# A change to a kernel

A Trainium2 kernel in raw Bass. Each change is traced through the code before it is run; then its result is given, and at the end why.

## The inputs

The reference program's inputs, by name, type and shape:

~~~text
L0_attn_a_x: float32 [2, 512, 512]
L0_attn_a_Wqkv: float32 [512, 384]
L0_attn_a_bqkv: float32 [384]
L0_attn_a_Wo: float32 [128, 512]
L0_attn_a_bo: float32 [512]
L0_attn_b_wq: float32 [4096, 512]
L0_attn_b_wk: float32 [1024, 512]
L0_attn_b_wv: float32 [1024, 512]
L0_attn_b_wo: float32 [512, 4096]
L0_ffn_w_gate: float32 [1376, 512]
L0_ffn_w_up: float32 [1376, 512]
L0_ffn_w_down: float32 [512, 1376]
~~~

## The kernel

This version passes the check below. Parts that the changes do not touch are left out, as marked.

~~~python
from contextlib import ExitStack
import numpy as np
import concourse.bass as bass
from concourse import mybir
F32 = mybir.dt.float32
F32R = mybir.dt.float32r
ALU = mybir.AluOpType
ACT = mybir.ActivationFunctionType
AX_X = mybir.AxisListType.X
P = 128
NB = 2
SEQ = 512
TB = SEQ // P
NT = NB * TB
C = 512
CK = C // P
INTER = 1376
NI = -(-INTER // P)
HEADS, KVH = 32, 8
GH = HEADS // KVH
SYS, IMG = 35, 72
BOOST = SYS + IMG
SCALE = float(1.0 / np.sqrt(np.float32(P)))
EPS = 1e-5
LOWEST = float(np.finfo(np.float32).min)
ROUND = float(3 << 22)
TRI = [0, 1, 3, 6]
PAIRS = 10
A_PIECES = 4
F_PER = 3
B_PER = 10
F_BASE = A_PIECES
B_BASE = F_BASE + F_PER * NI
RAW = 6
B_RAW = 5
def need(eng, sem, count):
    if not (isinstance(count, int) and count <= 0):
        eng.wait_ge(sem, count)
def build(nc, x_in, weights, bqkv, bo, rope_q, rope_k, masks, out):
    with ExitStack() as ctx:
        place = [nc.sbuf_base]
        def sb(name, shape, dt=F32):
            size = int(np.prod(shape[1:])) * 4
            t = nc.alloc_sbuf_tensor_at(name, shape, dt, offset=place[0])
            place[0] += -(-size // 32) * 32
            return t
        def sem(name):
            return ctx.enter_context(nc.semaphore(name))
# ... lines 49 to 59 left out
        xn_tmp = sb("xn_tmp", [P, 2, C])
# ... lines 61 to 95 left out
        wo_hi = sb("wo_hi", [P, GH, C], F32R)
# ... lines 97 to 107 left out
        v_hi = sb("v_hi", [P, NB, TB, P], F32R)
        v_lo = sb("v_lo", [P, NB, TB, P], F32R)
        prob0 = sb("prob0", [P, GH, 3 * P])
        prob1 = sb("prob1", [P, GH, 4 * P])
        pt_hi = sb("pt_hi", [P, 2, 512], F32R)
        pt_lo = sb("pt_lo", [P, 2, 512], F32R)
        o_hi = sb("o_hi", [P, GH, P], F32R)
        o_lo = sb("o_lo", [P, GH, P], F32R)
        rq_cos = sb("rq_cos", [P, 2, 512])
        rq_sin = sb("rq_sin", [P, 2, 512])
        rk_cos = sb("rk_cos", [P, TB, P])
        rk_sin = sb("rk_sin", [P, TB, P])
        k2_tmp = sb("k2_tmp", [P, P])
        tab_q = sb("tab_q", [P, 2, SEQ])
        tab_k = sb("tab_k", [P, 2, TB, P])
# ... lines 123 to 131 left out
        bank = [ctx.enter_context(nc.psum_tensor(f"bank{i}", [P, 512], F32)) for i in range(8)]
# ... lines 133 to 140 left out
        hi_done = sem("hi_done")
        lo_done = sem("lo_done")
# ... lines 143 to 156 left out
        kv_done, kv_rot, kv_rope, kt_done, kh_done, k2_scaled, k2_round, k_done, vh_done, v_done = (
            sem(n) for n in ("kv_done", "kv_rot", "kv_rope", "kt_done", "kh_done", "k2_scaled",
                             "k2_round", "k_done", "vh_done", "v_done"))
        k1_zero = sem("k1_zero")
        q_done, q_read, q_sum, q_hi, q_lo = (
            sem(n) for n in ("q_done", "q_read", "q_sum", "q_hi", "q_lo"))
        s_done, s_scaled, min_done, exp_done, rec_done, norm_done = (
            sem(n) for n in ("s_done", "s_scaled", "min_done", "exp_done", "rec_done", "norm_done"))
        pt_done, pth_done, ptl_done, o_done, oh_done, ol_done, y_done, y_res = (
            sem(n) for n in ("pt_done", "pth_done", "ptl_done", "o_done", "oh_done", "ol_done",
                             "y_done", "y_res"))
        lo_f = [A_PIECES, A_PIECES + 2 * NI + B_PER * KVH]
        lo_b = A_PIECES + 2 * NI
# ... lines 170 to 188 left out
            def load(s, piece, slot, sem_):
                w = before(s)
                if w:
                    sp.wait_ge(*w)
                sp.dma_start(raw[:, slot, :], weights[piece]).then_inc(sem_, 16)
            for s in range(A_PIECES):
                load(s, s, s, ld_a[s])
            def ffn(n):
                base = F_BASE if n == 0 else B_BASE + B_PER * KVH
                def chunk(i):
                    for j in range(F_PER):
                        load(base + F_PER * i + j, F_BASE + F_PER * i + j, F_PER * (i % 2) + j,
                             ld_f[n][F_PER * (i % 2) + j])
                chunk(0)
                chunk(1)
                with sp.Fori(1, NI // 2) as p:
                    for par in range(2):
                        i = 2 * p + par
                        for j in range(F_PER):
                            if j == 2:
                                sp.wait_ge(wd_done, NI * n + i - 1)
                            else:
                                sp.wait_ge(lo_done, lo_f[n] + 2 * i - 4 + j + 1)
                            sp.dma_start(raw[:, F_PER * par + j, :], weights[F_BASE + F_PER * i + j])\
                              .then_inc(ld_f[n][F_PER * par + j], 16)
                chunk(NI - 1)
# ... lines 215 to 227 left out
            sp.wait_ge(stored, 16 * NT)
        def unit_order(b, first, last, group_first, group_last):
            fill = {
                (0, 0): [("kv", 1, 0)], (0, 1): [("y", -1, 2)], (0, 2): [("kv", 1, 1)],
                (0, 3): [("kv", 1, 2)],
                (1, 0): [("kv", 1, 3), ("kv_out", 1, 0)], (1, 1): [("y", -1, 3)],
                (1, 2): [("q", 1, (0, 0))], (1, 3): [("kt", 1, 0), ("q", 1, (0, 1))],
                (2, 0): [("q", 1, (1, 0))], (2, 1): [("q", 1, (1, 1))], (2, 2): [("y", 0, 0)],
                (2, 3): [("q", 1, (2, 0))],
                (3, 0): [("q", 1, (2, 1))], (3, 1): [("y", 0, 1)], (3, 2): [("q", 1, (3, 0))],
                (3, 3): [("q", 1, (3, 1))],
            }
            if b == 0:
                if not group_first:
                    for i, at in enumerate(((1, 1), (1, 2), (1, 3), (2, 0))):
                        fill[at].append(("w", 0, 6 + i))
                if not group_last:
                    fill[(2, 1)].append(("w", 2, 0))
                    fill[(2, 3)].append(("w", 2, 1))
            elif not group_last:
                for i in range(4):
                    fill[(0, i)].append(("w", 1, 2 + i))
            order = []
            for k in range(TB):
                back, tile = (0, k - 1) if k else (-1, TB - 1)
                for h in range(GH):
                    order.append(("s", 0, (k, h)))
                    order += fill[(k, h)]
                    if 1 <= h <= tile + 1:
                        order.append(("pv", back, (tile, h - 1)))
                    if (k, h) == (1, 0):
                        order.append(("pv", -1, (TB - 1, TB - 1)))
                    if h <= tile:
                        order.append(("t", back, (tile, h)))
            keep = []
            for what, d, arg in order:
                if d == -1 and first:
                    continue
                if d == 1 and last and what != "w":
                    continue
                keep.append((what, d, arg))
            return keep
        FIRST_UNIT = [("kv", 0, t) for t in range(TB)] + [("kv_out", 0, 0)] \
            + [("q", 0, (0, 0)), ("q", 0, (0, 1)), ("kt", 0, 0)] \
            + [("q", 0, (h, half)) for h in range(1, GH) for half in range(2)]
        LAST_TURN = [("s_end", 0, 0), ("t", 0, (3, 0)), ("y", 0, 2), ("t", 0, (3, 1)),
                     ("pv", 0, (3, 0)), ("pv", 0, (3, 1)), ("t", 0, (3, 2)), ("t", 0, (3, 3)),
                     ("pv", 0, (3, 2)), ("pv", 0, (3, 3)), ("y", 0, 3)]
        def walk(eng, run):
            for what, _, arg in FIRST_UNIT:
                run(what, 0, 0, arg, (True, False))
            def group(g, group_first=False, group_last=False):
                for b in range(NB):
                    first, last = group_first and b == 0, group_last and b == 1
                    for what, d, arg in unit_order(b, first, last, group_first, group_last):
                        if what == "w":
                            run(what, g + (1 if arg < 6 else 0), 0, arg, (first, last))
                        else:
                            run(what, g + (b + d) // NB, (b + d) % NB, arg, (first, last))
            group(0, group_first=True)
            with eng.Fori(1, KVH - 1) as g:
                group(g)
            group(KVH - 1, group_last=True)
            for what, _, arg in LAST_TURN:
                run(what, KVH - 1, NB - 1, arg, (False, True))
        def w_parts(j):
            if j < 2:
                return tuple(w[:, 2 * j:2 * j + 2, :].rearrange("p c d -> p (c d)") for w in (wkv_hi, wkv_lo))
            if j < 6:
                return tuple(w[:, j - 2].rearrange("p c d -> p (c d)") for w in (wq_hi, wq_lo))
            return wo_hi[:, j - 6, :], wo_lo[:, j - 6, :]
        def gu_part(w, par, j):
            return w[:, par, j].rearrange("p c d -> p (c d)")
        def a_part(w, j):
            return w[:, j].rearrange("p c d -> p (c d)")
        f_steps = NB * NI + NT
        @block.gpsimd
        def _(pool):
            pool.memset(ident[:], 0.0).then_inc(ident_set, 1)
            pool.memset(mhalf[:], -0.5).then_inc(ident_set, 1)
            pool.wait_ge(ident_set, 2)
            pool.affine_select(out=ident[:], in_=ident[:], compare_op=ALU.not_equal, fill=1.0, base=0,
                               pattern=[[-1, P]], channel_multiplier=1).then_inc(ident_ready, 1)
            def split_lo(count, slot, hi, lo):
                pool.wait_ge(hi_done, count)
                pool.tensor_tensor(lo, raw[:, slot, :], hi.bitcast(F32), ALU.subtract)\
                    .then_inc(lo_done, 1)
            def norm(n):
                for t in range(NT):
                    pool.wait_ge(ln_eps, NT * n + t + 1)
                    pool.tensor_tensor(rstd[:, t, :], vare[:, t, :], mhalf[:], ALU.pow)\
                        .then_inc(ln_rstd, 1)
            def signs(count, slot):
                pool.wait_ge(f_vald, count)
                pool.tensor_tensor(f_val[:, slot, :], f_val[:, slot, :], f_sgn[:, slot, :], ALU.mult)\
                    .then_inc(f_sgd, 1)
            def ffn(n):
                def gu_lo(i, par):
                    for j in range(2):
                        split_lo(lo_f[n] + 2 * i + j + 1, F_PER * par + j,
                                 gu_part(wgu_hi, par, j), gu_part(wgu_lo, par, j))
                def chunk(i, par, last=False):
                    if not last:
                        gu_lo(i + 1, 1 - par)
                    for b in range(NB):
                        signs(f_steps * n + NB * i + b + 1, b)
                gu_lo(0, 0)
                norm(1 + 2 * n)
                chunk(0, 0)
                chunk(1, 1)
                with pool.Fori(1, NI // 2) as p:
                    for par in range(2):
                        chunk(2 * p + par, par)
                chunk(NI - 1, 0, last=True)
                for t in range(NT):
                    signs(f_steps * n + NB * NI + t + 1, t % 2)
            def run(what, g, b, arg, flags):
                u = NB * g + b
                if what == "w":
                    split_lo(lo_b + B_PER * g + arg + 1, arg % B_RAW, *w_parts(arg))
                elif what == "kv_out":
                    pool.wait_ge(kv_rot, u + 1)
                    pool.tensor_tensor(rk_cos[:], rk_cos[:], rk_sin[:], ALU.add).then_inc(kv_rope, 1)
                elif what == "q" and arg[1] == 1:
                    h = arg[0]
                    pool.wait_ge(q_read, GH * u + h + 1)
                    pool.tensor_tensor(rq_cos[:, h % 2, :], rq_cos[:, h % 2, :], rq_sin[:, h % 2, :],
                                       ALU.add).then_inc(q_sum, 1)
                    pool.wait_ge(q_hi, GH * u + h + 1)
                    pool.tensor_tensor(qT_lo[:, b, h, :], rq_cos[:, h % 2, :],
                                       qT_hi[:, b, h, :].bitcast(F32), ALU.subtract).then_inc(q_lo, 1)
            norm(0)
            for j in range(A_PIECES):
                split_lo(j + 1, j, a_part(aw_hi, j), a_part(aw_lo, j))
            pool.wait_ge(small_in, 32)
            for t in range(NT):
                pool.wait_ge(a_res, t + 1)
                pool.tensor_tensor(x[:, t, :], x[:, t, :], a_bo[:], ALU.add).then_inc(a_bod, 1)
            ffn(0)
            for j in range(B_PER):
# ... lines 368 to 372 left out
        def _(act):
# ... lines 374 to 378 left out
            def split_hi(slot, ready, count, hi):
                act.wait_ge(ready, count)
                act.activation(hi, raw[:, slot, :], ACT.Copy).then_inc(hi_done, 1)
            def norm(n):
                for t in range(NT):
                    act.wait_ge(ln_tr, NT * n + t + 1)
                    act.activation(xn_hi[:, :, P * t:P * t + P],
                                   bank[6 + t % 2][:].rearrange("p (c q) -> p c q", c=CK), ACT.Copy)\
                       .then_inc(ln_hi, 1)
# ... lines 388 to 416 left out
            def magnitude(slot, src, scale):
                act.activation(f_abs[:, slot, :], src, ACT.Abs, scale=scale).then_inc(f_absd, 1)
                act.activation(f_sgn[:, slot, :], src, ACT.Sign).then_inc(f_sgnd, 1)
            def ffn(n):
                def gu_hi(i, par):
                    loads = i // 2 + 1 if isinstance(i, int) else None
                    for j in range(2):
                        count = 16 * loads if loads is not None else (i - par) * 8 + 16
                        split_hi(F_PER * par + j, ld_f[n][F_PER * par + j], count, gu_part(wgu_hi, par, j))
                def chunk(i, par, last=False):
                    done = NB * NI * n + NB * i
                    for b in range(NB):
                        act.wait_ge(f_gate, done + b + 1)
                        act.activation(f_sil[:, b, :], bank[2 * b][:], ACT.Silu, scale=1.0 / 128.0)\
                           .then_inc(f_silu, 1)
                        if b == 0 and not last:
                            need(act, f_up, done)
                            gu_hi(i + 1, 1 - par)
                        need(act, f_sgd, f_steps * n + NB * i + b - 1)
                        act.wait_ge(f_zd, done + b + 1)
                        magnitude(b, f_z[:, b, :], 1.0)
                if n:
                    act.wait_ge(y_res, TB * NB * KVH)
                gu_hi(0, 0)
                norm(1 + 2 * n)
                chunk(0, 0)
                chunk(1, 1)
                with act.Fori(1, NI // 2) as p:
                    for par in range(2):
                        chunk(2 * p + par, par)
                chunk(NI - 1, 0, last=True)
                for t in range(NT):
                    act.wait_ge(f_sgd, f_steps * n + NB * NI + t - 1)
                    act.wait_ge(f_y, NT * n + t + 1)
                    magnitude(t % 2, bank[4 + t % 2][:], 128.0)
            def normalize(c, k, h):
                w = P * (k + 1)
                act.wait_ge(rec_done, c + 1)
                act.activation(prob[k % 2][:, h, 0:w], prob[k % 2][:, h, 0:w], ACT.Copy,
                               scale=rec[:, k, h:h + 1]).then_inc(norm_done, 1)
            def run(what, g, b, arg, flags):
                u = NB * g + b
                if what == "w":
                    if arg < 6:
                        if arg < 2:
                            need(act, kv_done, 2 * u)
                        else:
                            need(act, q_done, GH * (u - 1) + arg - 1)
                    else:
                        need(act, y_done, TB * u)
                    split_hi(arg % B_RAW, ld_b[arg % B_RAW], 32 * g + 16 * (arg // B_RAW + 1),
                             w_parts(arg)[0])
                elif what == "kv_out":
                    need(act, o_done, TB * (u - 1) if not isinstance(u, int) or u > 1 else 0)
                    for half in range(2):
                        act.wait_ge(kv_done, 2 * u + half + 1)
                        act.activation(v_hi[:, b, 2 * half:2 * half + 2, :],
                                       bank[half][:].rearrange("p (t n) -> p t n", t=2)[:, :, P:2 * P],
                                       ACT.Copy).then_inc(vh_done, 1)
                elif what == "kt":
                    act.wait_ge(kt_done, u + 1)
                    act.activation(k1_hi[:, b, 0:P], bank[2][:, 0:P], ACT.Copy)
                    act.activation(k2_hi[:, b, P:SEQ], bank[2][:, P:SEQ], ACT.Copy).then_inc(kh_done, 1)
                elif what == "q" and arg[1] == 1:
                    h = arg[0]
                    act.wait_ge(q_sum, GH * u + h + 1)
                    act.activation(qT_hi[:, b, h, :], rq_cos[:, h % 2, :], ACT.Copy).then_inc(q_hi, 1)
                elif what == "s":
                    k, h = arg
                    c = 16 * u + GH * k + h
                    if not (flags[0] and k == 0 and h == 0):
                        normalize(c - 1, k if h else (k - 1) % TB, (h - 1) % GH)
                    w = P * (k + 1)
                    act.wait_ge(min_done, c + 1)
                    act.activation(prob[k % 2][:, h, 0:w], prob[k % 2][:, h, 0:w], ACT.Exp,
                                   bias=nmax[:, k, h:h + 1], scale=-1.0, accum_out=esum[:, k, h:h + 1])\
                       .then_inc(exp_done, 1)
                elif what == "s_end":
                    normalize(16 * u + 15, TB - 1, GH - 1)
                elif what == "t":
                    j = PAIRS * u + TRI[arg[0]] + arg[1]
                    par = (TRI[arg[0]] + arg[1]) % 2
                    act.wait_ge(pt_done, j + 1)
                    act.activation(pt_hi[:, par, :], bank[5 + par][:], ACT.Copy).then_inc(pth_done, 1)
                elif what == "pv" and arg[0] == arg[1]:
                    act.wait_ge(o_done, TB * u + arg[0] + 1)
                    act.activation(o_hi[:].rearrange("p h q -> p (h q)"), bank[7][:], ACT.Copy)\
                       .then_inc(oh_done, 1)
            ffn(0)
            act.wait_ge(f_res, NT)
            act.dma_start(tab_q[:], rope_q).then_inc(table_in, 16)
            act.dma_start(tab_k[:], rope_k).then_inc(table_in, 16)
            act.dma_start(tab_m[:], masks).then_inc(table_in, 16)
            for j in range(B_PER):
# ... lines 511 to 515 left out
        def _(dve):
            def norm(n, x_ready):
                def tile(t):
                    x_ready(t)
                    dve.bn_stats(stats[:, t, :], x[:, t, :]).then_inc(ln_stat, 1)
                    dve.wait_ge(ln_stat, NT * n + t + 1)
                    dve.bn_aggr(mv[:, t, :], stats[:, t, :]).then_inc(ln_aggr, 1)
                    dve.wait_ge(ln_aggr, NT * n + t + 1)
                    dve.tensor_scalar(vare[:, t, :], mv[:, t, 1:2], EPS, None, ALU.add).then_inc(ln_eps, 1)
                def center(t):
                    dve.wait_ge(ln_rstd, NT * n + t + 1)
                    need(dve, ln_tr, NT * n + t - 1)
                    dve.tensor_scalar(xn_tmp[:, t % 2, :], x[:, t, :], mv[:, t, 0:1], rstd[:, t, 0:1],
                                      ALU.subtract, ALU.mult).then_inc(ln_xn, 1)
                def lo(t):
                    dve.wait_ge(ln_hi, NT * n + t + 1)
                    dve.tensor_tensor(xn_lo[:, :, P * t:P * t + P],
                                      bank[6 + t % 2][:].rearrange("p (c q) -> p c q", c=CK),
                                      xn_hi[:, :, P * t:P * t + P].bitcast(F32), ALU.subtract)\
                       .then_inc(ln_lo, 1)
                for t in range(NT + 3):
                    if t < NT:
                        tile(t)
                    if 1 <= t < NT + 1:
                        center(t - 1)
                    if t >= 3:
                        lo(t - 3)
# ... lines 543 to 590 left out
            def ffn(n):
                def down_split(i, par):
                    count = 16 * (i // 2 + 1) if isinstance(i, int) else (i - par) * 8 + 16
                    dve.wait_ge(ld_f[n][F_PER * par + 2], count)
                    dve.tensor_scalar(wd_hi[:, i, :], raw[:, F_PER * par + 2, :], 1.0, None, ALU.mult)\
                       .then_inc(wd_h, 1)
                    dve.wait_ge(wd_h, NI * n + i + 1)
                    dve.tensor_tensor(wd_lo[:, i, :], raw[:, F_PER * par + 2, :],
                                      wd_hi[:, i, :].bitcast(F32), ALU.subtract).then_inc(wd_done, 1)
                def quantized(i, b):
                    dve.wait_ge(f_sgd, f_steps * n + NB * i + b + 1)
                    dve.tensor_scalar(inner[:, i, b, :], f_val[:, b, :], 127.0, None, ALU.min)\
                       .then_inc(f_qd, 1)
                def chunk(i, par):
                    for b in range(NB):
                        done = NB * NI * n + NB * i + b
                        dve.wait_ge(f_silu, done + 1)
                        dve.wait_ge(f_up, done + 1)
                        dve.tensor_tensor(f_z[:, b, :], bank[2 * b + 1][:], f_sil[:, b, :], ALU.mult)\
                           .then_inc(f_zd, 1)
                        if b == 0:
                            if not (isinstance(i, int) and i == 0):
                                quantized(i - 1, 1)
                            down_split(i, par)
                        else:
                            quantized(i, 0)
                        truncate(f_steps * n + NB * i + b + 1, b)
                chunk(0, 0)
                chunk(1, 1)
                with dve.Fori(1, NI // 2) as p:
                    for par in range(2):
                        chunk(2 * p + par, par)
                chunk(NI - 1, 0)
                quantized(NI - 1, 1)
                def add(t):
                    dve.wait_ge(f_sgd, f_steps * n + NB * NI + t + 1)
                    dve.scalar_tensor_tensor(out=x[:, t, :], in0=f_val[:, t % 2, :], scalar=127.0,
                                             in1=x[:, t, :], op0=ALU.min, op1=ALU.add).then_inc(f_res, 1)
                for t in range(NT + 1):
                    if t:
                        add(t - 1)
                    if t < NT:
                        truncate(f_steps * n + NB * NI + t + 1, t % 2)
            def run(what, g, b, arg, flags):
                u = NB * g + b
                if what == "kv_out":
                    for half in range(2):
                        ps = bank[half][:].rearrange("p (t n) -> p t n", t=2)
                        ts = slice(2 * half, 2 * half + 2)
                        dve.wait_ge(vh_done, 2 * u + half + 1)
                        if half == 0:
                            need(dve, kt_done, u)
                        dve.tensor_tensor(rk_cos[:, ts, :], ps[:, :, 0:P], tab_k[:, 0, ts, :], ALU.mult)
                        dve.tensor_tensor(rk_sin[:, ts, 0:P // 2], ps[:, :, P // 2:P],
                                          tab_k[:, 1, ts, 0:P // 2], ALU.mult)
                        r = dve.tensor_tensor(rk_sin[:, ts, P // 2:P], ps[:, :, 0:P // 2],
                                              tab_k[:, 1, ts, P // 2:P], ALU.mult)
                    r.then_inc(kv_rot, 1)
                    for half in range(2):
                        ts = slice(2 * half, 2 * half + 2)
                        r = dve.tensor_tensor(v_lo[:, b, ts, :],
                                              bank[half][:].rearrange("p (t n) -> p t n", t=2)[:, :, P:2 * P],
                                              v_hi[:, b, ts, :].bitcast(F32), ALU.subtract)
                    r.then_inc(v_done, 1)
                elif what == "kt":
                    dve.wait_ge(kh_done, u + 1)
                    dve.tensor_tensor(k2_tmp[:], bank[2][:, 0:P], colscale, ALU.mult).then_inc(k2_scaled, 1)
                    dve.tensor_tensor(k1_lo[:, b, 0:P], bank[2][:, 0:P], k1_hi[:, b, 0:P].bitcast(F32),
                                      ALU.subtract)
# ... lines 660 to 664 left out
                    dve.tensor_tensor(k2_lo[:, b, 0:P], k2_tmp[:], k2_hi[:, b, 0:P].bitcast(F32),
                                      ALU.subtract).then_inc(k_done, 1)
                elif what == "q" and arg[1] == 1:
                    h = arg[0]
# ... lines 669 to 674 left out
                    dve.tensor_tensor(rq_sin[half:P, h % 2, :], ps[0:half, :], tab_q[0:half, 1, :],
                                      ALU.mult).then_inc(q_read, 1)
                elif what == "s":
                    k, h = arg
# ... lines 679 to 683 left out
                    if k == 0:
                        dve.tensor_tensor(p_out, src, rowscale, ALU.mult).then_inc(s_scaled, 1)
                        dve.wait_ge(s_scaled, GH * u + h + 1)
                        src = p_out
                    if not (flags[0] and k == 0 and h == 0):
                        sums(c - 1, k if h else (k - 1) % TB, (h - 1) % GH)
                    dve.tensor_tensor_reduce(p_out, src, causal[:, 512 - w:512], -SCALE, -LOWEST,
                                             ALU.add, ALU.min, nmax[:, k, h:h + 1]).then_inc(min_done, 1)
                elif what == "s_end":
                    sums(16 * u + 15, TB - 1, GH - 1)
                elif what == "t":
                    j = PAIRS * u + TRI[arg[0]] + arg[1]
                    par = (TRI[arg[0]] + arg[1]) % 2
                    dve.wait_ge(pth_done, j + 1)
                    dve.tensor_tensor(pt_lo[:, par, :], bank[5 + par][:], pt_hi[:, par, :].bitcast(F32),
                                      ALU.subtract).then_inc(ptl_done, 1)
                elif what == "pv" and arg[0] == arg[1]:
                    dve.wait_ge(oh_done, TB * u + arg[0] + 1)
                    dve.tensor_tensor(o_lo[:].rearrange("p h q -> p (h q)"), bank[7][:],
                                      o_hi[:].rearrange("p h q -> p (h q)").bitcast(F32),
                                      ALU.subtract).then_inc(ol_done, 1)
                elif what == "y":
                    dve.wait_ge(y_done, TB * u + arg + 1)
                    t = TB * b + arg
                    dve.tensor_tensor(x[:, t, :], bank[Y_BANK[arg]][:], x[:, t, :], ALU.add)\
                       .then_inc(y_res, 1)
            def sums(c, k, h):
                dve.wait_ge(exp_done, c + 1)
                dve.reciprocal(rec[:, k, h:h + 1], esum[:, k, h:h + 1]).then_inc(rec_done, 1)
# ... lines 713 to 718 left out
            walk(dve, run)
            norm(3, lambda t: dve.wait_ge(y_res, TB * (NB * (KVH - 1) + t // TB) + t % TB + 1))
            ffn(1)
        @block.tensor
        def _(pe):
            def product(out_ap, terms, start=True, stop=True):
                n = len(terms)
                for i, (s_hi, s_lo, m_hi, m_lo) in enumerate(terms):
                    pe.matmul(out_ap, s_lo, m_hi, start=start and i == 0, stop=False)
                    pe.matmul(out_ap, s_hi, m_lo, start=False, stop=False)
                    r = pe.matmul(out_ap, s_hi, m_hi, start=False, stop=stop and i == n - 1)
                return r
            def norm(n):
                for t in range(NT):
                    pe.wait_ge(ln_xn, NT * n + t + 1)
                    need(pe, ln_lo, NT * n + t - 1)
                    for c in range(CK):
                        r = pe.transpose(bank[6 + t % 2][:, P * c:P * c + P],
                                         xn_tmp[:, t % 2, P * c:P * c + P], ident[:])
                    r.then_inc(ln_tr, 1)
# ... lines 739 to 791 left out
            def ffn(n):
                def chunk(i, par):
                    for b in range(NB):
                        cols = slice(SEQ * b, SEQ * b + SEQ)
                        done = NB * NI * n + NB * i + b
                        if b == 0:
                            pe.wait_ge(lo_done, lo_f[n] + 2 * i + 2)
                        need(pe, f_zd, done - 1)
                        for j in range(2):
                            product(bank[2 * b + j][:],
                                    [(wgu_hi[:, par, j, c, :], wgu_lo[:, par, j, c, :], xn_hi[:, c, cols],
                                      xn_lo[:, c, cols]) for c in range(CK)])\
                                .then_inc((f_gate, f_up)[j], 1)
                norm(1 + 2 * n)
                pe.wait_ge(ln_lo, NT * (2 + 2 * n))
                chunk(0, 0)
                chunk(1, 1)
                with pe.Fori(1, NI // 2) as p:
                    for par in range(2):
                        chunk(2 * p + par, par)
                chunk(NI - 1, 0)
                pe.wait_ge(wd_done, NI * (n + 1))
                for t in range(NT):
                    b, q = t // TB, slice(P * (t % TB), P * (t % TB) + P)
                    pe.wait_ge(f_qd, NB * NI * (n + 1) - 1 + b)
                    if t > 1:
                        pe.wait_ge(f_sgnd, f_steps * n + NB * NI + t - 1)
                    for i in range(NI):
                        pe.matmul(bank[4 + t % 2][:], inner[:, i, b, q], wd_lo[:, i, :], start=i == 0,
                                  stop=False)
                        r = pe.matmul(bank[4 + t % 2][:], inner[:, i, b, q], wd_hi[:, i, :], start=False,
                                      stop=i == NI - 1)
                    r.then_inc(f_y, 1)
            def run(what, g, b, arg, flags):
# ... lines 826 to 828 left out
                if what == "kv":
                    t = arg
                    if t == 0:
                        pe.wait_ge(lo_done, lo_b + B_PER * g + 2)
                    if t in (0, 2) and not (isinstance(u, int) and u < 2):
                        pe.wait_ge(y_res, TB * (u - 2) + t // 2 + 1)
                    tok = slice(SEQ * b + P * t, SEQ * b + P * t + P)
                    r = product(bank[t // 2][:, 2 * P * (t % 2):2 * P * (t % 2) + 2 * P],
                                [(xn_hi[:, c, tok], xn_lo[:, c, tok], wkv_hi[:, c, :], wkv_lo[:, c, :])
                                 for c in range(CK)])
                    if t % 2:
                        r.then_inc(kv_done, 1)
                elif what == "q":
                    h, half = arg
                    if half == 0:
                        pe.wait_ge(lo_done, lo_b + B_PER * g + 3 + h)
                        if h < 2:
                            pe.wait_ge(v_done, u + 1)
                        elif h == 2:
                            pe.wait_ge(k_done, u + 1)
                        else:
                            pe.wait_ge(q_read, GH * u + 3)
                    cols = slice(SEQ * b, SEQ * b + SEQ)
                    r = product(bank[Q_BANK[h]][:],
                                [(wq_hi[:, h, c, :], wq_lo[:, h, c, :], xn_hi[:, c, cols], xn_lo[:, c, cols])
# ... lines 854 to 856 left out
                elif what == "kt":
                    pe.wait_ge(kv_rope, u + 1)
                    if not (isinstance(u, int) and u < 2):
                        pe.wait_ge(y_res, TB * (u - 1))
                    for t in range(TB):
                        r = pe.transpose(bank[2][:, P * t:P * t + P], rk_cos[:, t, :], ident[:])
                    r.then_inc(kt_done, 1)
                elif what == "s":
                    k, h = arg
# ... lines 866 to 876 left out
                elif what == "t":
# ... lines 878 to 882 left out
                    for h in range(GH):
                        r = pe.transpose(bank[5 + par][:, P * h:P * h + P],
                                         prob[k % 2][:, h, P * kt:P * kt + P], ident[:])
                    r.then_inc(pt_done, 1)
                elif what == "pv":
                    k, kt = arg
                    par = (TRI[k] + kt) % 2
                    pe.wait_ge(ptl_done, PAIRS * u + TRI[k] + kt + 1)
                    if kt == 0:
                        need(pe, ol_done, TB * u + k)
                    r = product(bank[7][:], [(v_hi[:, b, kt, :], v_lo[:, b, kt, :], pt_hi[:, par, :],
                                              pt_lo[:, par, :])], start=kt == 0, stop=kt == k)
                    if kt == k:
                        r.then_inc(o_done, 1)
                elif what == "y":
                    k = arg
                    pe.wait_ge(ol_done, TB * u + k + 1)
                    if k == 0:
                        pe.wait_ge(lo_done, lo_b + B_PER * g + B_PER)
                    if last and k < 2:
                        pe.wait_ge(y_res, TB * u)
                    elif k == 0:
                        pe.wait_ge(q_read, GH * (u + 1) + 1)
                    elif k == 1:
                        pe.wait_ge(q_read, GH * (u + 1) + 2)
                    elif k == 2:
                        if not last:
                            pe.wait_ge(q_read, GH * (u + 1) + 4)
                    else:
                        pe.wait_ge(y_res, TB * u + 3)
                    product(bank[Y_BANK[k]][:], [(o_hi[:, h, :], o_lo[:, h, :], wo_hi[:, h, :],
                                                  wo_lo[:, h, :]) for h in range(GH)]).then_inc(y_done, 1)
            ffn(0)
            norm(2)
            pe.wait_ge(ln_lo, 3 * NT)
            pe.wait_ge(k1_zero, 2 * NB)
            walk(pe, run)
            ffn(1)
Q_BANK = [0, 1, 2, 2]
Y_BANK = [0, 1, 2, 2]
def tables():
    inv = (np.float32(1.0) / np.float32(10000.0) ** (np.arange(0, P, 2, dtype=np.float32) / np.float32(P)))
    ang = np.arange(SEQ, dtype=np.float32)[:, None] * inv[None, :].astype(np.float32)
    emb = np.concatenate([ang, ang], axis=1)
    cos, sin = np.cos(emb).astype(np.float32), np.sin(emb).astype(np.float32)
    signed = np.concatenate([-sin[:, :P // 2], sin[:, P // 2:]], axis=1)
    swapped = np.concatenate([signed[:, P // 2:], signed[:, :P // 2]], axis=1)
    rope_q = np.ascontiguousarray(np.stack([cos.T, swapped.T], axis=1))
    rope_k = np.stack([cos, signed]).reshape(2, TB, P, P).transpose(2, 0, 1, 3)
    q, k = np.arange(P)[:, None], np.arange(P)[None, :]
    causal = np.zeros((P, 4 * P), np.float32)
    causal[:, 3 * P:] = np.where(q >= k, 0.0, LOWEST)
    keys = np.where(k < SYS, 0.5, np.where(k < BOOST, 1.5, 1.0))
    rows = np.where(q >= BOOST, keys, 1.0)
    masks = np.concatenate([causal, rows, np.broadcast_to(keys, (P, P))], axis=1)
    return rope_q, np.ascontiguousarray(rope_k), np.ascontiguousarray(masks.astype(np.float32))
def kernel(**inputs):
# ... lines 940 to 943 left out
    def columns(w, n):
        return w.reshape(CK, P, n, P).transpose(2, 1, 0, 3).reshape(n, P, CK * P)
# ... lines 946 to 949 left out
    kv = np.stack([a["attn_b_wk"].reshape(KVH, P, C), a["attn_b_wv"].reshape(KVH, P, C)], axis=1)
    kv = kv.reshape(KVH, 2, P, 2, 2, P).transpose(0, 3, 5, 4, 1, 2).reshape(KVH, 2, P, C)
# ... lines 952 to 964 left out
    args = [nc.dram_tensor(n, v.shape, mybir.dt.from_np(v.dtype), kind="ExternalInput").ap()
            for n, v in arrays.items()]
    out = nc.dram_tensor("out", a["attn_a_x"].shape, F32, kind="ExternalOutput").ap()
# ... lines 968 to 970 left out
~~~

## The check

Each version is built for the chip and then run in the instruction-level simulator with its race detector on. The run must end, and the outputs must be finite and agree with the reference within bounds. A version can fail by a data race, a semaphore race, a deadlock, NaN or inf, wrong values, a read of memory that it has not written, or a refusal by the build. The simulator fills memory that was never written with NaN and refuses most reads of bytes that still belong to an earlier tile.

## Change 1, to the kernel above

~~~diff
--- before.py
+++ after.py
@@ -111,12 +111,12 @@
         prob1 = sb("prob1", [P, GH, 4 * P])
         pt_hi = sb("pt_hi", [P, 2, 512], F32R)
         pt_lo = sb("pt_lo", [P, 2, 512], F32R)
-        o_hi = sb("o_hi", [P, GH, P], F32R)
-        o_lo = sb("o_lo", [P, GH, P], F32R)
+        o_hi = sb("o_hi", [P, 2, GH, P], F32R)
+        o_lo = sb("o_lo", [P, 2, GH, P], F32R)
         rq_cos = sb("rq_cos", [P, 2, 512])
         rq_sin = sb("rq_sin", [P, 2, 512])
-        rk_cos = sb("rk_cos", [P, TB, P])
-        rk_sin = sb("rk_sin", [P, TB, P])
+        rk_cos = xn_tmp[:, 0, :].rearrange("p (t d) -> p t d", t=TB)
+        rk_sin = xn_tmp[:, 1, :].rearrange("p (t d) -> p t d", t=TB)
         k2_tmp = sb("k2_tmp", [P, P])
         tab_q = sb("tab_q", [P, 2, SEQ])
         tab_k = sb("tab_k", [P, 2, TB, P])
@@ -162,8 +162,9 @@
             sem(n) for n in ("q_done", "q_read", "q_sum", "q_hi", "q_lo"))
         s_done, s_scaled, min_done, exp_done, rec_done, norm_done = (
             sem(n) for n in ("s_done", "s_scaled", "min_done", "exp_done", "rec_done", "norm_done"))
-        pt_done, pth_done, ptl_done, o_done, oh_done, ol_done, y_done, y_res = (
-            sem(n) for n in ("pt_done", "pth_done", "ptl_done", "o_done", "oh_done", "ol_done",
+        pv_done = sem("pv_done")
+        pt_done, pth_done, ptl_done, oh_done, ol_done, y_done, y_res = (
+            sem(n) for n in ("pt_done", "pth_done", "ptl_done", "oh_done", "ol_done",
                              "y_done", "y_res"))
         lo_f = [A_PIECES, A_PIECES + 2 * NI + B_PER * KVH]
         lo_b = A_PIECES + 2 * NI
@@ -228,18 +229,26 @@
             sp.wait_ge(stored, 16 * NT)
         def unit_order(b, first, last, group_first, group_last):
             fill = {
-                (0, 0): [("kv", 1, 0)], (0, 1): [("y", -1, 2)], (0, 2): [("kv", 1, 1)],
-                (0, 3): [("kv", 1, 2)],
-                (1, 0): [("kv", 1, 3), ("kv_out", 1, 0)], (1, 1): [("y", -1, 3)],
-                (1, 2): [("q", 1, (0, 0))], (1, 3): [("kt", 1, 0), ("q", 1, (0, 1))],
-                (2, 0): [("q", 1, (1, 0))], (2, 1): [("q", 1, (1, 1))], (2, 2): [("y", 0, 0)],
-                (2, 3): [("q", 1, (2, 0))],
-                (3, 0): [("q", 1, (2, 1))], (3, 1): [("y", 0, 1)], (3, 2): [("q", 1, (3, 0))],
+                (0, 0): [("q_out", 0, 3), ("kv", 1, 0)],
+                (0, 1): [("y", -1, 2)],
+                (0, 2): [("kv", 1, 1)],
+                (0, 3): [("kv", 1, 2), ("kv_out", 1, 0)],
+                (1, 0): [("kv", 1, 3)],
+                (1, 1): [("q", 1, (0, 0))],
+                (1, 2): [("q", 1, (0, 1)), ("kv_out", 1, 1)],
+                (1, 3): [("y", -1, 3)],
+                (2, 0): [("q", 1, (1, 0)), ("kt", 1, 0), ("q_out", 1, 0)],
+                (2, 1): [("q", 1, (1, 1))],
+                (2, 2): [("q", 1, (2, 0))],
+                (2, 3): [("y", 0, 0), ("q_out", 1, 1)],
+                (3, 0): [("q", 1, (2, 1))],
+                (3, 1): [("y", 0, 1)],
+                (3, 2): [("q", 1, (3, 0)), ("q_out", 1, 2)],
                 (3, 3): [("q", 1, (3, 1))],
             }
             if b == 0:
                 if not group_first:
-                    for i, at in enumerate(((1, 1), (1, 2), (1, 3), (2, 0))):
+                    for i, at in enumerate(((1, 3), (2, 0), (2, 1), (2, 2))):
                         fill[at].append(("w", 0, 6 + i))
                 if not group_last:
                     fill[(2, 1)].append(("w", 2, 0))
@@ -247,18 +256,23 @@
             elif not group_last:
                 for i in range(4):
                     fill[(0, i)].append(("w", 1, 2 + i))
+            turn_at, use_at = {}, {}
+            for back in (-1, 0):
+                for tile in range(TB):
+                    for kt in range(tile + 1):
+                        at = 4 * TB * back + GH * (tile + 1) + kt + 1
+                        for when, table in ((at, turn_at), (at + 1, use_at)):
+                            if 0 <= when < 4 * TB:
+                                table[divmod(when, GH)] = (back, (tile, kt))
             order = []
             for k in range(TB):
-                back, tile = (0, k - 1) if k else (-1, TB - 1)
                 for h in range(GH):
                     order.append(("s", 0, (k, h)))
                     order += fill[(k, h)]
-                    if 1 <= h <= tile + 1:
-                        order.append(("pv", back, (tile, h - 1)))
-                    if (k, h) == (1, 0):
-                        order.append(("pv", -1, (TB - 1, TB - 1)))
-                    if h <= tile:
-                        order.append(("t", back, (tile, h)))
+                    if (k, h) in use_at:
+                        order.append(("pv", *use_at[(k, h)]))
+                    if (k, h) in turn_at:
+                        order.append(("t", *turn_at[(k, h)]))
             keep = []
             for what, d, arg in order:
                 if d == -1 and first:
@@ -267,11 +281,12 @@
                     continue
                 keep.append((what, d, arg))
             return keep
-        FIRST_UNIT = [("kv", 0, t) for t in range(TB)] + [("kv_out", 0, 0)] \
+        FIRST_UNIT = [("kv", 0, t) for t in range(TB)] + [("kv_out", 0, 0), ("kv_out", 0, 1)] \
             + [("q", 0, (0, 0)), ("q", 0, (0, 1)), ("kt", 0, 0)] \
-            + [("q", 0, (h, half)) for h in range(1, GH) for half in range(2)]
-        LAST_TURN = [("s_end", 0, 0), ("t", 0, (3, 0)), ("y", 0, 2), ("t", 0, (3, 1)),
-                     ("pv", 0, (3, 0)), ("pv", 0, (3, 1)), ("t", 0, (3, 2)), ("t", 0, (3, 3)),
+            + [("q", 0, (1, 0)), ("q", 0, (1, 1)), ("q_out", 0, 0), ("q", 0, (2, 0)), ("q", 0, (2, 1)),
+               ("q_out", 0, 1), ("q", 0, (3, 0)), ("q", 0, (3, 1)), ("q_out", 0, 2)]
+        LAST_TURN = [("s_end", 0, 0), ("pv", 0, (2, 2)), ("t", 0, (3, 0)), ("t", 0, (3, 1)), ("y", 0, 2),
+                     ("pv", 0, (3, 0)), ("t", 0, (3, 2)), ("pv", 0, (3, 1)), ("t", 0, (3, 3)),
                      ("pv", 0, (3, 2)), ("pv", 0, (3, 3)), ("y", 0, 3)]
         def walk(eng, run):
             for what, _, arg in FIRST_UNIT:
@@ -345,14 +360,16 @@
                 u = NB * g + b
                 if what == "w":
                     split_lo(lo_b + B_PER * g + arg + 1, arg % B_RAW, *w_parts(arg))
-                elif what == "kv_out":
-                    pool.wait_ge(kv_rot, u + 1)
-                    pool.tensor_tensor(rk_cos[:], rk_cos[:], rk_sin[:], ALU.add).then_inc(kv_rope, 1)
+                elif what == "kv_out" and arg == 1:
+                    pool.wait_ge(kv_rot, 2 * u + 2)
+                    pool.tensor_tensor(rk_cos, rk_cos, rk_sin, ALU.add).then_inc(kv_rope, 1)
                 elif what == "q" and arg[1] == 1:
                     h = arg[0]
                     pool.wait_ge(q_read, GH * u + h + 1)
                     pool.tensor_tensor(rq_cos[:, h % 2, :], rq_cos[:, h % 2, :], rq_sin[:, h % 2, :],
                                        ALU.add).then_inc(q_sum, 1)
+                elif what == "q_out":
+                    h = arg
                     pool.wait_ge(q_hi, GH * u + h + 1)
                     pool.tensor_tensor(qT_lo[:, b, h, :], rq_cos[:, h % 2, :],
                                        qT_hi[:, b, h, :].bitcast(F32), ALU.subtract).then_inc(q_lo, 1)
@@ -467,18 +484,19 @@
                     split_hi(arg % B_RAW, ld_b[arg % B_RAW], 32 * g + 16 * (arg // B_RAW + 1),
                              w_parts(arg)[0])
                 elif what == "kv_out":
-                    need(act, o_done, TB * (u - 1) if not isinstance(u, int) or u > 1 else 0)
-                    for half in range(2):
-                        act.wait_ge(kv_done, 2 * u + half + 1)
-                        act.activation(v_hi[:, b, 2 * half:2 * half + 2, :],
-                                       bank[half][:].rearrange("p (t n) -> p t n", t=2)[:, :, P:2 * P],
-                                       ACT.Copy).then_inc(vh_done, 1)
+                    half = arg
+                    act.wait_ge(kv_done, 2 * u + half + 1)
+                    if not (isinstance(u, int) and u < 2):
+                        act.wait_ge(pv_done, PAIRS * (u - 2) + TRI[3] + 2 * half + 2)
+                    act.activation(v_hi[:, b, 2 * half:2 * half + 2, :],
+                                   bank[half][:].rearrange("p (t n) -> p t n", t=2)[:, :, P:2 * P],
+                                   ACT.Copy).then_inc(vh_done, 1)
                 elif what == "kt":
                     act.wait_ge(kt_done, u + 1)
                     act.activation(k1_hi[:, b, 0:P], bank[2][:, 0:P], ACT.Copy)
                     act.activation(k2_hi[:, b, P:SEQ], bank[2][:, P:SEQ], ACT.Copy).then_inc(kh_done, 1)
-                elif what == "q" and arg[1] == 1:
-                    h = arg[0]
+                elif what == "q_out":
+                    h = arg
                     act.wait_ge(q_sum, GH * u + h + 1)
                     act.activation(qT_hi[:, b, h, :], rq_cos[:, h % 2, :], ACT.Copy).then_inc(q_hi, 1)
                 elif what == "s":
@@ -499,8 +517,8 @@
                     act.wait_ge(pt_done, j + 1)
                     act.activation(pt_hi[:, par, :], bank[5 + par][:], ACT.Copy).then_inc(pth_done, 1)
                 elif what == "pv" and arg[0] == arg[1]:
-                    act.wait_ge(o_done, TB * u + arg[0] + 1)
-                    act.activation(o_hi[:].rearrange("p h q -> p (h q)"), bank[7][:], ACT.Copy)\
+                    act.wait_ge(pv_done, PAIRS * u + TRI[arg[0]] + arg[0] + 1)
+                    act.activation(o_hi[:, arg[0] % 2].rearrange("p h q -> p (h q)"), bank[7][:], ACT.Copy)\
                        .then_inc(oh_done, 1)
             ffn(0)
             act.wait_ge(f_res, NT)
@@ -634,24 +652,19 @@
             def run(what, g, b, arg, flags):
                 u = NB * g + b
                 if what == "kv_out":
-                    for half in range(2):
-                        ps = bank[half][:].rearrange("p (t n) -> p t n", t=2)
-                        ts = slice(2 * half, 2 * half + 2)
-                        dve.wait_ge(vh_done, 2 * u + half + 1)
-                        if half == 0:
-                            need(dve, kt_done, u)
-                        dve.tensor_tensor(rk_cos[:, ts, :], ps[:, :, 0:P], tab_k[:, 0, ts, :], ALU.mult)
-                        dve.tensor_tensor(rk_sin[:, ts, 0:P // 2], ps[:, :, P // 2:P],
-                                          tab_k[:, 1, ts, 0:P // 2], ALU.mult)
-                        r = dve.tensor_tensor(rk_sin[:, ts, P // 2:P], ps[:, :, 0:P // 2],
-                                              tab_k[:, 1, ts, P // 2:P], ALU.mult)
-                    r.then_inc(kv_rot, 1)
-                    for half in range(2):
-                        ts = slice(2 * half, 2 * half + 2)
-                        r = dve.tensor_tensor(v_lo[:, b, ts, :],
-                                              bank[half][:].rearrange("p (t n) -> p t n", t=2)[:, :, P:2 * P],
-                                              v_hi[:, b, ts, :].bitcast(F32), ALU.subtract)
-                    r.then_inc(v_done, 1)
+                    half = arg
+                    ps = bank[half][:].rearrange("p (t n) -> p t n", t=2)
+                    ts = slice(2 * half, 2 * half + 2)
+                    dve.wait_ge(vh_done, 2 * u + half + 1)
+                    if half == 0:
+                        need(dve, kt_done, u)
+                    dve.tensor_tensor(rk_cos[:, ts, :], ps[:, :, 0:P], tab_k[:, 0, ts, :], ALU.mult)
+                    dve.tensor_tensor(rk_sin[:, ts, 0:P // 2], ps[:, :, P // 2:P],
+                                      tab_k[:, 1, ts, 0:P // 2], ALU.mult)
+                    dve.tensor_tensor(rk_sin[:, ts, P // 2:P], ps[:, :, 0:P // 2],
+                                      tab_k[:, 1, ts, P // 2:P], ALU.mult).then_inc(kv_rot, 1)
+                    dve.tensor_tensor(v_lo[:, b, ts, :], ps[:, :, P:2 * P],
+                                      v_hi[:, b, ts, :].bitcast(F32), ALU.subtract).then_inc(v_done, 1)
                 elif what == "kt":
                     dve.wait_ge(kh_done, u + 1)
                     dve.tensor_tensor(k2_tmp[:], bank[2][:, 0:P], colscale, ALU.mult).then_inc(k2_scaled, 1)
@@ -699,8 +712,8 @@
                                       ALU.subtract).then_inc(ptl_done, 1)
                 elif what == "pv" and arg[0] == arg[1]:
                     dve.wait_ge(oh_done, TB * u + arg[0] + 1)
-                    dve.tensor_tensor(o_lo[:].rearrange("p h q -> p (h q)"), bank[7][:],
-                                      o_hi[:].rearrange("p h q -> p (h q)").bitcast(F32),
+                    dve.tensor_tensor(o_lo[:, arg[0] % 2].rearrange("p h q -> p (h q)"), bank[7][:],
+                                      o_hi[:, arg[0] % 2].rearrange("p h q -> p (h q)").bitcast(F32),
                                       ALU.subtract).then_inc(ol_done, 1)
                 elif what == "y":
                     dve.wait_ge(y_done, TB * u + arg + 1)
@@ -830,8 +843,10 @@
                     t = arg
                     if t == 0:
                         pe.wait_ge(lo_done, lo_b + B_PER * g + 2)
-                    if t in (0, 2) and not (isinstance(u, int) and u < 2):
-                        pe.wait_ge(y_res, TB * (u - 2) + t // 2 + 1)
+                    if t == 0 and not (isinstance(u, int) and u < 2):
+                        pe.wait_ge(y_res, TB * (u - 2) + 1)
+                    if t == 2:
+                        need(pe, q_read, GH * u)
                     tok = slice(SEQ * b + P * t, SEQ * b + P * t + P)
                     r = product(bank[t // 2][:, 2 * P * (t % 2):2 * P * (t % 2) + 2 * P],
                                 [(xn_hi[:, c, tok], xn_lo[:, c, tok], wkv_hi[:, c, :], wkv_lo[:, c, :])
@@ -843,11 +858,13 @@
                     if half == 0:
                         pe.wait_ge(lo_done, lo_b + B_PER * g + 3 + h)
                         if h < 2:
-                            pe.wait_ge(v_done, u + 1)
+                            pe.wait_ge(v_done, 2 * u + h + 1)
                         elif h == 2:
                             pe.wait_ge(k_done, u + 1)
+                        elif isinstance(u, int) and u == 0:
+                            pe.wait_ge(q_read, 2)
                         else:
-                            pe.wait_ge(q_read, GH * u + 3)
+                            pe.wait_ge(y_res, TB * (u - 1) + 2)
                     cols = slice(SEQ * b, SEQ * b + SEQ)
                     r = product(bank[Q_BANK[h]][:],
                                 [(wq_hi[:, h, c, :], wq_lo[:, h, c, :], xn_hi[:, c, cols], xn_lo[:, c, cols])
@@ -858,6 +875,8 @@
                     pe.wait_ge(kv_rope, u + 1)
                     if not (isinstance(u, int) and u < 2):
                         pe.wait_ge(y_res, TB * (u - 1))
+                    elif u == 1:
+                        pe.wait_ge(q_read, 3)
                     for t in range(TB):
                         r = pe.transpose(bank[2][:, P * t:P * t + P], rk_cos[:, t, :], ident[:])
                     r.then_inc(kt_done, 1)
@@ -892,12 +911,11 @@
                         need(pe, ol_done, TB * u + k)
                     r = product(bank[7][:], [(v_hi[:, b, kt, :], v_lo[:, b, kt, :], pt_hi[:, par, :],
                                               pt_lo[:, par, :])], start=kt == 0, stop=kt == k)
-                    if kt == k:
-                        r.then_inc(o_done, 1)
+                    r.then_inc(pv_done, 1)
                 elif what == "y":
                     k = arg
                     pe.wait_ge(ol_done, TB * u + k + 1)
-                    if k == 0:
+                    if k == 0 and b == 0:
                         pe.wait_ge(lo_done, lo_b + B_PER * g + B_PER)
                     if last and k < 2:
                         pe.wait_ge(y_res, TB * u)
@@ -907,10 +925,10 @@
                         pe.wait_ge(q_read, GH * (u + 1) + 2)
                     elif k == 2:
                         if not last:
-                            pe.wait_ge(q_read, GH * (u + 1) + 4)
+                            pe.wait_ge(q_read, GH * (u + 1) + 3)
                     else:
                         pe.wait_ge(y_res, TB * u + 3)
-                    product(bank[Y_BANK[k]][:], [(o_hi[:, h, :], o_lo[:, h, :], wo_hi[:, h, :],
+                    product(bank[Y_BANK[k]][:], [(o_hi[:, k % 2, h, :], o_lo[:, k % 2, h, :], wo_hi[:, h, :],
                                                   wo_lo[:, h, :]) for h in range(GH)]).then_inc(y_done, 1)
             ffn(0)
             norm(2)
@@ -918,7 +936,7 @@
             pe.wait_ge(k1_zero, 2 * NB)
             walk(pe, run)
             ffn(1)
-Q_BANK = [0, 1, 2, 2]
+Q_BANK = [0, 1, 2, 1]
 Y_BANK = [0, 1, 2, 2]
 def tables():
     inv = (np.float32(1.0) / np.float32(10000.0) ** (np.arange(0, P, 2, dtype=np.float32) / np.float32(P)))
~~~

### Trace

1. The hunks, in order.
   - `o_hi`, `o_lo` become [P, 2, GH, P]; `rk_cos`, `rk_sin` become views of `xn_tmp`.
   - `o_done` gives way to `pv_done`, counted per pair.
   - `fill` is rewritten: `kv_out` by halves, new `q_out`, and pieces 6..9 of "w" move to (1,3), (2,0), (2,1), (2,2).
   - `turn_at`/`use_at` place "t" and "pv"; `FIRST_UNIT` and `LAST_TURN` change.
   - Pool: `kv_rot` 2u+2, `q_out`. ACT: `kv_out` waits on `pv_done`, `q_out`, `o_hi` slot.
   - DVE: halves, with `kv_rot` and `v_done` counted twice a unit.
   - PE: waits of kv, q, kt and y; `pv_done` on every pair; `Q_BANK` [0,1,2,1].

2. Space and aliasing. `o_hi` and `o_lo` grow 2048 bytes each, and the two rk buffers release 2048 each, so the total is level. `xn_tmp[:, 0, :]` has 512 columns, which is TB*P. Does `norm(2)` still use it when `kv_out` writes? DVE ends that norm with `lo(7)` behind `ln_hi`, which follows `ln_tr`, so the transposes have finished. `norm(3)` comes after DVE's last "kt", which waited `kh_done`. Both ends are ordered.

3. `rk_cos` between units. Half 0 waits `need(dve, kt_done, u)`; half 1 is later on DVE's FIFO. Pool's sum waits `kv_rot` 2u+2, and kt waits `kv_rope`. The scratch chain is closed.

4. Can ACT's `v_hi` write meet a reader from two units earlier? For preparing unit v in unit v-1, half 0 waits `PAIRS*(v-2)+6+2`, meaning pairs (3,0) and (3,1). Pair (3,1) of the earlier unit has at = -16+16+1+1 = 2 and use 3, so its "t" is at (0,2) and its "pv" at (0,3). ACT's `kv_out` at (0,3) follows its own part of that "t", and PE needs nothing later from ACT. Half 1 waits ten pairs; (3,3) is used at slot 5 = (1,1), before (1,2). There is neither an overlap nor a cycle.

5. Banks 0 to 2, by unit v.
   - kv 0 waits y 0 of v-2 (bank 0); kv 2 waits `q_read` 4v, covering head 3 of v-1 in bank 1.
   - q 0 waits `v_done` 2v+1, q 1 waits 2v+2, q 2 waits `k_done`. q 3 waits `y_res` 4(v-1)+2, that is y 1; at v = 0 it waits `q_read` 2.
   - kt waits y 3 of v-2, or `q_read` 3 at v = 1. y 2 waits `q_read` 4(u+1)+3.
   - In the last unit y 1 waits `y_res` 60, and DVE's read of q 3 lies before that increment on its FIFO. Each bank changes hands behind a wait.

6. Turn tables. Tile 0 pairs at 5, used 6; tile 1 at 9, 10, used 10, 11; tile 2 at 13..15, used 14..16; tile 3 at 17..20, used 18..21. (3,3) is transposed at (1,0) of the next unit, after "s" (1,0). Does that "s" overwrite it? The score writes `prob1` columns 0:256 and the transpose reads 384:512, so they are disjoint. Slot `o_hi[0]` is rewritten for tile 2 after y 0 at (2,3), and `o_hi[1]` for tile 3 after y 1 at (3,1). PE issues each rewriting pv after that y, and the Trainium skill's TensorE page states matmuls complete in program order, so `pv_done` covers the read.

7. `q_out`. Head 2 reuses `rq_cos` slot 0 after `q_out` 0 at (2,0), and head 3 reuses slot 1 after `q_out` 1 at (2,3). `q_out` 3 at the next (0,0) precedes "s" (0,3). DVE's slot-reuse wait is among the left-out lines. Nothing printed makes a cycle.

8. The "w" order. For b = 0 in groups 1..6 both branches run:
   `enumerate(((1, 3), (2, 0), (2, 1), (2, 2)))` appends 6, 7, 8, 9, and then `fill[(2, 1)].append(("w", 2, 0))` and `fill[(2, 3)].append(("w", 2, 1))`.
   Walked in slot order this gives 6, 7, 8, next group's 0, then 9, then next group's 1. Before the change 9 sat at (2,0), ahead of next 0. Piece 9 and next 0 have changed places.

9. Do the counts survive? Set g = 1 and L = `lo_b`. After piece 8, both `hi_done` and `lo_done` stand at L+19. ACT converts next 0, giving `hi_done` L+20, and piece 9 gives L+21. Pool reaches next 0 first and waits `lo_b + B_PER * g + arg + 1` with g = 2, arg = 0: L+21. It therefore stays until ACT's piece 9 at (2,2).
   Could that hang? Between, ACT needs "s" (2,2) and its neighbours. These depend on PE and DVE; pool has already issued `q_sum` for head 1 at (2,1) and `q_lo` for head 0 at (2,0). Printed lines show no need for a later pool result, so ACT arrives and pool goes on.

10. Pool then subtracts next 0 and raises `lo_done` to L+20. Only afterwards does it execute piece 9, writing `wo_lo[:, 3, :]` and reading raw slot 9 % 5 = 4, raising `lo_done` to L+21. PE at (2,3) runs y 0 of unit 2 with
   `pe.wait_ge(lo_done, lo_b + B_PER * g + B_PER)`, which is L+20. That wait is met by next 0's increment. The product then reads `wo_lo[:, h, :]` for h = 0..3, including row 3.

11. Is piece 9's write ordered with that read by another path? y 0 also waits `ol_done` 4u+1 (DVE) and `q_read` 4(u+1)+1 (DVE, head 0 of the next unit). Neither needs pool past (2,1). PE's q (2,0) at (2,2) waits `lo_done` L+15 and `k_done`. "s" (2,3) depends on scores, which pool does not touch. `q_out` 1 at (2,3) comes after y 0 in the list and PE does not wait for it there. No printed edge remains. `wo_hi[:, 3, :]` is safe: pool's wait for L+21 on `hi_done` follows ACT's write, and L+20 on `lo_done` follows that wait. Of the two, only `wo_lo` row 3 is exposed, in each of groups 1..6.

12. `lo_done` has one incrementing engine and `hi_done` another, each FIFO, so no wait is met by competing increments. The SP refill of raw slot 4 may have the same off-by-one against piece 9's raw read, but `before` and its loop are left out.

13. Weighing. Bank handovers, aliases and the new turn tables hold. The exchanged order of piece 9 and next 0 leaves y 0's weight wait one subtraction short, on any schedule; wrong values would follow only if timing exposed it, while the ordering gap itself is permanent. A race on `wo_lo[:, 3, :]` between pool and PE in group 1 is forecast.

Verdict before the run: it fails with a data race (chance of passing: 5 in 100).

### Result

The version failed with a data race.

~~~text
RaceCondition: Single-core race (core 0)
READ(wo_lo_90) without proper synchronization with prior op WRITE(wo_lo_90) which is Pool instruction #148, but this READ is only synchronized with Pool instructions through #147.
Prior Instruction I-775 :  PL TensorTensor wait:S[hi_done]>=R[Pool_tmp_772] out=[dt.float32r@wo_lo_90_set+1536:[[2048, 128], [1, 512]]] in=[dt.float32@raw_53_set+2048:[[3072, 128], [1, 512]], dt.float32@wo_hi_89_set+1536:[[2048, 128], [1, 512]]] op=AluOpType.subtract  update:S[lo_done]++1
Current Instruction I-6418 :  PE Matmult out=[dt.float32@bank0_set:[[512, 128], [1, 512]]] in=[dt.float32r@wo_lo_90_set+1536:[[2048, 128], [1, 512]], dt.float32r@o_hi_107_set+384:[[1024, 128], [1, 128]]] start_tensor_calc=False stop_tensor_calc=False tile_size=(128, 128) tile_position=(0, 0) 
~~~

## Trying a fix

Steps 8 to 10 found this fault. The prior write, Pool #148 (I-775), is piece 9 at `wo_lo` offset 1536, row 3; the PE read I-6418 in bank0 is y 0, synchronized only through #147, likely next 0's subtraction. Piece 9 must precede next 0.

~~~diff
--- before.py
+++ after.py
@@ -252,5 +252,5 @@
                         fill[at].append(("w", 0, 6 + i))
                 if not group_last:
-                    fill[(2, 1)].append(("w", 2, 0))
+                    fill[(2, 2)].append(("w", 2, 0))
                     fill[(2, 3)].append(("w", 2, 1))
             elif not group_last:
~~~

Piece 9 is appended to (2,2) before next 0, and next 1 stays at (2,3), so both counters again follow piece order. L+20 on `lo_done` then means piece 9 is subtracted. Next 0 still follows all kv of its group, and its reader comes in the next unit. Left-out slot-reuse waits, or a race hidden behind this one, are the remaining risk; the printed handovers look sound. Chance of passing: 85 in 100.

The patched version passed the check.

The pass confirms that exchanging piece 9 and next 0 caused this race, and no race hidden behind it showed; the patched version was not run on a chip. The patch cures the fault and adds no wait. It gives up only next 0's place at (2,1), also in group 0, where pieces 6 to 9 are absent. Next 1 at (2,3) already follows piece 9, so it needs no move. The forecast's risk rested on left-out waits.

## Why change 1 failed

The rule comes from the code: a wait for a cumulative count covers a piece only if the count cannot be reached before that piece is done. In the kernel above, piece 9 stood at (2,0), ahead of next 0 at (2,1), so the count that `y` 0 waits for could be reached by no other piece.

A chip would be exposed too: the Trainium skill's architecture overview says that engines run independently and that unsynced access to one memory is a real hazard. Whether wrong numbers appear depends on timing (not run).

The trace in hindsight. The forecast of the trace was right, and steps 8 to 11 decided it. Step 7's `rq_cos` slot reuse, step 11's claim about scores and step 12's raw refill rest on left-out lines. The failing run stopped at this race, so it settles nothing about the accesses of steps 2 to 7 that come after it. The patched version keeps the aliases, the new `Q_BANK` and the turn tables, and the check accepts them there. It restores the piece order, and step 12's possible second fault did not show.

To carry over. When a schedule edit moves work counted by one cumulative semaphore, list the new order of every counted item, including the next group's, and check that each wait's number still cannot be reached before the items it protects are done.
